# Two-layer gated cross-attention over masked media tokens, with feed-forward and RMS norm

A Trainium2 kernel in raw Bass, and a series of changes to it. Each change is traced through the code, then its result is given.

TensorE, VectorE and ScalarE walk one list of items built by `body_order`: `FIRST` once, `BODY` once per batch but the last, then `LAST`, with the first pairs of a batch computed inside the pass before it. TensorE writes scores to `score_set` and other products to four `aux` banks handed out by `side_banks`; ScalarE turns scores into exponentials in `ring`, and VectorE does maxima, reciprocals and scaling. GpSimd's `sums` adds the blocks of `ring` into `acc`, which TensorE's item `D` reduces to softmax denominators. The sync engine loads inputs and prefetches the next batch's media into `nat0`. Semaphores that only count upward order everything: `upto` waits for `b * PER[name] + k`, and a tail of `Fori` loops, with one batch per lane in each trip, does the feed-forward and second layer.

## The inputs

The reference program's inputs, by name, type and shape:

~~~text
x: float32 [4, 256, 256]
ctx_1024: float32 [4, 1601, 128]
mask_BxS2_bk0: bool [4, 1601]
L0_xattn_ln_q_g: float32 [256]
L0_xattn_ln_q_b: float32 [256]
L0_xattn_Wq: float32 [256, 1024]
L0_xattn_Wkv: float32 [128, 2048]
L0_xattn_Wo: float32 [1024, 256]
L0_xattn_attn_gate: float32 [1]
L0_xattn_ln_ff_g: float32 [256]
L0_xattn_ln_ff_b: float32 [256]
L0_xattn_W1: float32 [256, 1024]
L0_xattn_W2: float32 [1024, 256]
L0_xattn_ff_gate: float32 [1]
L1_xattn_W_mem: float32 [256, 128]
L1_xattn_W_gate: float32 [256, 512]
L1_xattn_b_gate: float32 [256]
L1_xattn_norm_w: float32 [256]
~~~

## The kernel

This version passes the check below. Parts that the changes do not touch are left out, as marked.

~~~python
import concourse.bass as bass
from concourse import mybir
from contextlib import ExitStack
F32 = mybir.dt.float32
F32R = mybir.dt.float32r
U8 = mybir.dt.uint8
ACT = mybir.ActivationFunctionType
ALU = mybir.AluOpType
AX = mybir.AxisListType
P = 128
BIG = 2.0 ** 100
RECIPROCAL_PARTS = 4
PAIRS = 8
KEY_GROUPS = 7
SCORE_STEPS = 8
AHEAD = {"S": PAIRS, "M": PAIRS, "N": PAIRS, "R": PAIRS, "K": PAIRS, "L": PAIRS, "A": PAIRS, "D": PAIRS, "E": PAIRS,
         "F": PAIRS, "V": PAIRS // 2, "G": PAIRS // 2, "O": 1, "H": 1, "T": 1, "B": 1, "C": 1, "P": 1, "X": 1, "Z": 1,
         "W": 1, "I": 1}
FULL_EXTRAS = {2: "G.3", 3: "T.1.0 T.1.1 T.1.2", 4: "T.1.3 T.1.4", 5: "W.1", 6: "G.4", 7: "G.5", 9: "O.0 H.0 G.6"}
COLUMN_EXTRAS = {2: "B.1", 3: "X.1", 4: "C.1 Z.1", 5: "P.1.0 P.1.1", 7: "I.1"}
def items(words):
    return [(w[0],) + tuple(int(n) for n in w.split(".")[1:]) for w in words.split()]
def row_phase(j):
    out = []
    for g in range(KEY_GROUPS):
        out += [("S", j, g), ("M", j + 1, g)]
    return out + [("M", j + 1, SCORE_STEPS - 1)]
def full_phase(j):
    units = range(4) if j % 2 == 0 else range(4, KEY_GROUPS)
    n = j // 2 + 1
    out = [("N", j + 1)] + items(FULL_EXTRAS.get(j, ""))
    for c in range(4):
        out += [("K", j + 2, c), ("L", j + 2, c), ("E", j - 1, c)]
        if c < len(units):
            out.append(("V", n, units[c]))
    return out + [("F", j - 1), ("R", j + 1)]
def column_phase(j):
    return items(COLUMN_EXTRAS.get(j, "")) + [("A", j), ("D", j)]
def body_order():
    return [i for j in range(2, PAIRS + 2) for i in row_phase(j) + full_phase(j) + column_phase(j)]
def first_order(body):
    ahead = [i for i in body if i[1] >= AHEAD[i[0]]]
    early = items("X.1 B.1 Z.1 W.1 G.4 T.1.0 T.1.1 T.1.2 T.1.3 T.1.4 C.1 P.1.0 P.1.1")
    return early + [i for i in ahead if i not in early]
def cross_attention_kernel(nc, x, media, media_mask, ln_q_g, ln_q_b, Wq, Wkv, Wo, attn_gate,
                           ln_ff_g, ln_ff_b, W1, W2, ff_gate, W_mem, W_gate, b_gate, norm_w, out):
    BATCH, TOK, DIM = x.shape
    KEYS, MED = media.shape[1:]
    INNER = Wq.shape[1]
    FF = W1.shape[1]
    HD = 64
    QT = TOK // P
    DT = DIM // P
    FT = FF // P
    KT = -(-KEYS // P)
    TAIL = KEYS - (KT - 1) * P
    GROUPS = -(-KT // 2)
    KPAD = KEYS + KEYS % 2
    assert QT == 2 and DT == 2 and MED == P and TOK == 256 and KT % 2 == 1
    CHUNKS = [(0, 402), (402, 802), (802, 1202), (1202, KPAD)]
    NCH = len(CHUNKS)
    HALVES = [(0, 802), (802, KEYS)]
    LN_EPS, RMS_EPS = 1e-5, 1e-6
    Q_SCALE = HD ** -0.5
    L1_SCALE = float(DIM) ** -0.5
    TURN = 3
    TUNITS = -(-KT // TURN)
    assert (INNER // (2 * HD), GROUPS, NCH * QT, TUNITS) == (PAIRS, KEY_GROUPS, SCORE_STEPS, 5)
    ABANKS = 4
    BODY = body_order()
    FIRST = first_order(BODY)
    LAST = [i for i in BODY if i[1] < AHEAD[i[0]]]
    assert sorted(FIRST) == sorted(i for i in BODY if i[1] >= AHEAD[i[0]])
    USES_BANK = "TWGKVRAOM"
    def side_banks():
        table, n = {}, 0
        for item in BODY:
            if item[0] == "M":
                n += n % 2
            if item[0] in USES_BANK:
                table[item] = n % ABANKS
                n += 2 if item[0] == "M" else 1
        return table
    BANK = side_banks()
    def banks_of(item):
        return [BANK[item] + i for i in range(2 if item[0] == "M" else 1)]
    def back(item):
        return (item[0], item[1] - AHEAD[item[0]]) + item[2:]
    def occupants(order, held):
        table, held = {}, dict(held)
        for item in order:
            if item[0] in USES_BANK:
                table[item] = [held[k] for k in banks_of(item) if k in held]
                for k in banks_of(item):
                    held[k] = item
        return table, held
# ... lines 97 to 100 left out
    IN_LAST, _ = occupants(LAST, held)
# ... lines 102 to 105 left out
    LANES = 2
    assert BATCH % LANES == 0
    with ExitStack() as ctx:
        phase = ExitStack()
        def sb(name, shape, dt=F32):
            return ctx.enter_context(nc.sbuf_tensor(name, shape, dt))
        def ph(name, shape, dt=F32):
            return phase.enter_context(nc.sbuf_tensor(name, shape, dt))
        def sem(name):
            return ctx.enter_context(nc.semaphore(name))
# ... lines 116 to 165 left out
        def lanes(name, shape, dt=F32):
            return [ph(f"{name}{lane}", shape, dt) for lane in range(LANES)]
# ... lines 168 to 188 left out
        psum = ctx.enter_context(nc.psum_tensor("psum", [P, 4096], F32))
# ... lines 190 to 196 left out
        PER = {"media_in": 32,
               "t_full": TUNITS, "w_full": 1, "g_full": PAIRS // 2, "k_full": NCH * PAIRS, "v_full": GROUPS * PAIRS // 2,
               "m_full": 2 * SCORE_STEPS * PAIRS, "r_full": PAIRS, "s_full": 2 * GROUPS * PAIRS, "ad_full": PAIRS,
               "o_full": 1,
               "k_hi": NCH * PAIRS, "v_in": GROUPS * PAIRS // 2, "q_hi": PAIRS // 2, "zt_in": 1, "nm_in": PAIRS,
               "p_ready": GROUPS * PAIRS, "od_in": PAIRS, "mt_hi": 2,
               "k_lo": NCH * PAIRS, "m_max": SCORE_STEPS * PAIRS, "m4_ready": PAIRS, "negl_ready": PAIRS,
               "q_lo": PAIRS // 2, "mt_in": TUNITS, "rec_ready": RECIPROCAL_PARTS * PAIRS, "ot_ready": PAIRS,
               "x1_ready": 1, "mt_mixed": 2, "mt_lo": 2, "inv_ready": 1, "qs_ready": 1, "var_ready": 1, "z_ready": 1,
               "maskrow_ready": 1, "attention_step": 7,
               "acc_done": GROUPS * PAIRS, "rstd_ready": 1}
        NAMES = list(PER) + """norms_in norms_psum norms_ready kv_in wq_in weights_in consts identity kv_hi kv_split
            gates_ready gate_weights_in wmt_psum wmt_ready late_weights_in x0_in x_in mask0_in tail_step""".split()
        LANE_NAMES = """media_in media_t_psum media_hi media_lo pad_ready var_ready rstd_ready z_ready zt_psum zt_ready
            ff1_psum gelu_ready ff2_psum x2_ready x2t_psum x2t_ready gm_psum gm_hi_ready gm_lo_ready l1_scores
            l1_max l1_exp pt_psum pt_act pt_dve u_psum u_ready ctx_psum ctx_ready ct_psum ct_ready gate_psum
            gate_ready fused_ready square_ready ssq_ready rms_ready out_ready out_stored""".split()
        S = {n: sem("s_" + n) for n in NAMES}
        S.update({(n, lane): sem(f"s_{n}_{lane}") for n in LANE_NAMES for lane in range(LANES)})
        TAIL_STEPS = 7 * LANES
        START = {(n, lane): by for n, by in (("u_psum", 1), ("gate_ready", 1), ("out_stored", 16))
                 for lane in range(LANES)}
        def need(eng, name, b, per, k):
            eng.wait_ge(S[name], b * per + (k + START.get(name, 0)))
        def upto(eng, name, b, k):
            if b * PER[name] + k > 0:
                eng.wait_ge(S[name], b * PER[name] + k)
        def emptied(eng, b, item):
            kind, n = item[0], item[1]
            if kind == "K":
                upto(eng, "k_lo", b, n * NCH + item[2] + 1)
            elif kind == "V":
                upto(eng, "v_in", b, n * GROUPS + item[2] + 1)
            elif kind == "M":
                upto(eng, "m_max", b, n * SCORE_STEPS + item[2] + 1)
            elif kind == "T":
                upto(eng, "mt_in", b, n * TUNITS + item[2] + 1)
            elif kind == "R":
                upto(eng, "nm_in", b, n + 1)
            elif kind == "A":
                upto(eng, "od_in", b, n + 1)
            elif kind == "W":
                upto(eng, "zt_in", b, n + 1)
            elif kind == "G":
                upto(eng, "q_lo", b, n + 1)
            elif kind == "O":
                upto(eng, "x1_ready", b, n + 1)
        def split_mm(dst, parts):
            for n, (a, m) in enumerate(parts):
                mm = nc.tensor.matmul(dst, a, m, start=(n == 0), stop=(n == len(parts) - 1))
            return mm
        def rows_of(t):
            return P if t < KT - 1 else TAIL
        def turned(u):
            return u * TURN * P, min((u + 1) * TURN * P, KEYS)
        block = ctx.enter_context(nc.Block())
        @block.sync
        def _(sp):
            for name, value in START.items():
                sp.sem_inc(S[name], value)
            sp.dma_start(xs[:, 0, :, :], x_v[0, :, :, :]).then_inc(S["x0_in"], 16)
            sp.dma_start(mask8[:, 0, :], media_mask[0:1, :].broadcast_to([P, KEYS])).then_inc(S["mask0_in"], 16)
            sp.dma_start(nat0[:, 0:KT - 1, :], media_full[0, :, :, :]).then_inc(S["media_in"], 16)
            sp.dma_start(nat0[0:TAIL, KT - 1, :], media_tail[0, :, :]).then_inc(S["media_in"], 16)
            for i, row in enumerate((ln_q_g, ln_q_b, ln_ff_g, ln_ff_b)):
                sp.dma_start(normrows[i * DT:(i + 1) * DT, :], row.rearrange("(t p) -> t p", p=P))\
                    .then_inc(S["norms_in"], 16)
            sp.dma_start(raw_kv, Wkv).then_inc(S["kv_in"], 16)
            sp.dma_start(wq[:, :, :], Wq.rearrange("(t p) n -> p t n", p=P)).then_inc(S["wq_in"], 16)
            for dst, src in (
                (wo[:, :, :], Wo.rearrange("(t p) n -> p t n", p=P)),
                (gates[:, 0:1], attn_gate.rearrange("(a n) -> a n", a=1).broadcast_to([P, 1])),
                (gates[:, 1:2], ff_gate.rearrange("(a n) -> a n", a=1).broadcast_to([P, 1])),
            ):
                sp.dma_start(dst, src).then_inc(S["weights_in"], 16)
            for i in range(1, BATCH):
                sp.dma_start(xs[:, i, :, :], x_v[i, :, :, :]).then_inc(S["x_in"], 16)
                sp.dma_start(mask8[:, i, :], media_mask[i:i + 1, :].broadcast_to([P, KEYS])).then_inc(S["x_in"], 16)
            for b in range(BATCH - 1):
                upto(sp, "t_full", b, TUNITS)
                sp.dma_start(nat0[:, 0:KT - 1, :], media_full[b + 1, :, :, :]).then_inc(S["media_in"], 16)
                sp.dma_start(nat0[0:TAIL, KT - 1, :], media_tail[b + 1, :, :]).then_inc(S["media_in"], 16)
            upto(sp, "t_full", BATCH - 1, TUNITS)
            upto(sp, "g_full", BATCH - 1, PAIRS // 2)
            upto(sp, "k_full", BATCH - 1, PAIRS * NCH)
            upto(sp, "v_full", BATCH - 1, PAIRS // 2 * GROUPS)
            for dst, src in (
                (raw_wg[:, :, :], W_gate.rearrange("(t p) n -> p t n", p=P)),
                (wm[:, :, :], W_mem.rearrange("(t p) n -> p t n", p=P)),
                (bgate[:, :], b_gate.rearrange("(a n) -> a n", a=1)),
            ):
                sp.dma_start(dst, src).then_inc(S["gate_weights_in"], 16)
            for dst, src in (
                (w1[:, :, :], W1.rearrange("(t p) n -> p t n", p=P)),
                (w2[:, :, :], W2.rearrange("(t p) n -> p t n", p=P)),
                (normw[:, :], norm_w.rearrange("(a n) -> a n", a=1).broadcast_to([P, DIM])),
            ):
                sp.dma_start(dst, src).then_inc(S["late_weights_in"], 16)
            with sp.Fori(0, BATCH // LANES) as it:
                for lane in range(LANES):
                    need(sp, ("u_psum", lane), it, 1, 0)
                    sp.dma_start(nats[lane][:, 0:KT - 1, :], media_full[it * LANES + lane, :, :, :])\
                        .then_inc(S["media_in", lane], 16)
                    sp.dma_start(nats[lane][0:TAIL, KT - 1, :], media_tail[it * LANES + lane, :, :])\
                        .then_inc(S["media_in", lane], 16)
                for lane in range(LANES):
                    need(sp, ("out_ready", lane), it, QT, QT)
                    sp.dma_start(out_v[it * LANES + lane, :, :, :], ress[lane][:, :, :]).then_inc(S["out_stored", lane], 16)
            for lane in range(LANES):
                sp.wait_ge(S["out_stored", lane], 16 * (BATCH // LANES) + START["out_stored", lane])
        @block.gpsimd
        def _(pool):
            nc.gpsimd.memset(ident[:, :], 0.0).then_inc(S["identity"], 1)
            pool.wait_ge(S["identity"], 1)
            nc.gpsimd.affine_select(out=ident[:, :], in_=ident[:, :], compare_op=ALU.not_equal, fill=1.0,
                                    base=0, pattern=[[-1, P]], channel_multiplier=1).then_inc(S["identity"], 1)
            nc.gpsimd.memset(mhalf[:, :], -0.5).then_inc(S["identity"], 1)
            pool.wait_ge(S["identity"], 3)
            def reciprocal_root(lane, done):
                nc.gpsimd.tensor_tensor(rstd[:, lane, :], var[:, lane, :], mhalf[:, :], ALU.pow).then_inc(S[done], 1)
            def sums(b, next_batch):
                for j in range(PAIRS):
                    n0 = j * GROUPS
                    upto(pool, "p_ready", b, n0 + 2)
                    upto(pool, "ad_full", b, j)
                    nc.gpsimd.tensor_tensor(acc[:, :, :, :], ring[:, 0, :, :, :], ring[:, 1, :, :, :], ALU.add)\
                        .then_inc(S["acc_done"], 1)
                    for g in range(2, GROUPS - 1):
                        upto(pool, "p_ready", b, n0 + g + 1)
                        upto(pool, "acc_done", b, n0 + g - 1)
                        nc.gpsimd.tensor_tensor(acc[:, :, :, :], acc[:, :, :, :], ring[:, g, :, :, :], ALU.add)\
                            .then_inc(S["acc_done"], 1)
                    upto(pool, "acc_done", b, n0 + GROUPS - 2)
                    nc.gpsimd.tensor_tensor(acc[:, :, 0, :], acc[:, :, 0, :], acc[:, :, 1, :], ALU.add)\
                        .then_inc(S["acc_done"], 1)
                    upto(pool, "p_ready", b, n0 + GROUPS)
                    upto(pool, "acc_done", b, n0 + GROUPS - 1)
                    nc.gpsimd.tensor_tensor(acc[0:TAIL, :, 0, :], acc[0:TAIL, :, 0, :],
                                            ring[0:TAIL, GROUPS - 1, :, 0, :], ALU.add).then_inc(S["acc_done"], 1)
                    if next_batch and j == 3:
                        upto(pool, "var_ready", b, 2)
                        reciprocal_root(0, "rstd_ready")
            upto(pool, "var_ready", 0, 1)
            reciprocal_root(0, "rstd_ready")
            sums(0, True)
            for b in range(1, BATCH - 1):
                sums(b, True)
            sums(BATCH - 1, False)
            with pool.Fori(0, BATCH // LANES) as it:
                for lane in range(LANES):
                    need(pool, ("var_ready", lane), it, 1, 1)
                    reciprocal_root(lane, ("rstd_ready", lane))
                for lane in range(LANES):
                    need(pool, ("ssq_ready", lane), it, 1, 1)
                    reciprocal_root(lane, ("rms_ready", lane))
        @block.scalar
        def _(act):
            def attention(b, order):
                if order is FIRST:
                    act.wait_ge(S["norms_psum"], 1)
                    nc.scalar.copy(norms[:, :, :], score_set[0][:, 0:4 * DT].rearrange("p (a t) -> p a t", a=4))\
                        .then_inc(S["norms_ready"], 1)
                    act.wait_ge(S["norms_ready"], 1)
                for item in order:
                    kind, n = item[0], item[1]
                    if order is FIRST and item == ("T", 1, 0):
                        act.wait_ge(S["kv_in"], 16)
                        nc.scalar.copy(wk_hi[:, :], raw_kv[:, 0:INNER]).then_inc(S["kv_hi"], 1)
                        nc.scalar.copy(wv_hi[:, :], raw_kv[:, INNER:2 * INNER]).then_inc(S["kv_hi"], 1)
                    if kind in USES_BANK:
                        bank = aux[BANK[item]]
                    if kind == "P":
                        c0, c1 = HALVES[item[2]]
                        upto(act, "mt_mixed", b, 2 * n + item[2] + 1)
                        nc.scalar.copy(mt_hi[:, c0:c1], mt[:, c0:c1]).then_inc(S["mt_hi"], 1)
                    elif kind == "W":
                        upto(act, "w_full", b, n + 1)
                        for t in range(DT):
                            last = nc.scalar.activation(zt[:, t, :], bank[:, t * TOK:(t + 1) * TOK], ACT.Identity,
                                                        scale=norms[:, 0, t:t + 1], bias=norms[:, 1, t:t + 1])
                        last.then_inc(S["zt_in"], 1)
                    elif kind == "G":
                        upto(act, "g_full", b, n + 1)
                        upto(act, "qs_ready", b, n // (PAIRS // 2) + 1)
                        m = 2 * n % PAIRS
                        nc.scalar.activation(q_hi[:, m:m + 2, :], bank.rearrange("p (a q) -> p a q", a=2),
                                             ACT.Copy, scale=qs[:, 0:1]).then_inc(S["q_hi"], 1)
                    elif kind == "K":
                        c0, c1 = CHUNKS[item[2]]
                        upto(act, "k_full", b, n * NCH + item[2] + 1)
                        nc.scalar.copy(k_hi[:, n % 2, c0:c1], bank[:, 0:c1 - c0]).then_inc(S["k_hi"], 1)
                    elif kind == "V":
                        u = item[2]
                        upto(act, "v_full", b, n * GROUPS + u + 1)
                        r = rows_of(2 * u)
                        w = 2 if 2 * u + 1 < KT else 1
                        nc.scalar.copy(v[0:r, n % 2, 2 * u:2 * u + w, :],
                                       bank[0:r, 0:w * 256].rearrange("p (t n) -> p t n", t=w))\
                            .then_inc(S["v_in"], 1)
                    elif kind == "R":
                        upto(act, "r_full", b, n + 1)
                        nc.scalar.copy(nm[:, :], bank[:, 0:TOK]).then_inc(S["nm_in"], 1)
                    elif kind == "D":
                        upto(act, "ad_full", b, n + 1)
                        upto(act, "ot_ready", b, n)
                        nc.scalar.copy(od[:, :], aux[BANK[("A", n)]]).then_inc(S["od_in"], 1)
                    elif kind == "S":
                        g = item[2]
                        m = n * GROUPS + g
                        upto(act, "s_full", b, 2 * (m + 1))
                        if g < GROUPS - 1:
                            nc.scalar.activation(ring[:, g, :, :, :],
                                                 score_set[m % 2].rearrange("p (h i q) -> p h i q", h=2, i=2),
                                                 ACT.Exp).then_inc(S["p_ready"], 1)
                        else:
                            nc.scalar.activation(ring[0:TAIL, g, :, 0, :],
                                                 score_set[m % 2].rearrange("p (h i q) -> p h i q", h=2, i=2)
                                                 [0:TAIL, :, 0, :], ACT.Exp).then_inc(S["p_ready"], 1)
            attention(-1, FIRST)
            act.wait_ge(S["weights_in"], 16 * 3)
            nc.scalar.activation(gates[:, :], gates[:, :], ACT.Tanh).then_inc(S["gates_ready"], 1)
            for b in range(BATCH - 1):
                attention(b, BODY)
            attention(BATCH - 1, LAST)
            act.wait_ge(S["wmt_psum"], 1)
            nc.scalar.copy(wg[:, :, :], wide.rearrange("p (f n) -> p f n", f=2 * DT))
            nc.scalar.copy(wmt[:, :], wide_next[:, 0:DIM]).then_inc(S["wmt_ready"], 1)
            act.wait_ge(S["x1_ready"], BATCH)
            with act.Fori(0, BATCH // LANES) as it:
                for lane in range(LANES):
                    for half, (c0, c1) in enumerate(((0, 1024), (1024, KEYS))):
                        need(act, ("media_t_psum", lane), it, 2, half + 1)
                        nc.scalar.copy(mts_hi[lane][:, c0:c1], lane_psum[lane][:, c0:c1])\
                            .then_inc(S["media_hi", lane], 1)
                for lane in range(LANES):
                    need(act, ("zt_psum", lane), it, 1, 1)
                    for t in range(DT):
                        last = nc.scalar.activation(zts[lane][:, t, :], lane_bank[lane][0][:, t * TOK:(t + 1) * TOK],
                                                    ACT.Identity, scale=norms[:, 2, t:t + 1], bias=norms[:, 3, t:t + 1])
                    last.then_inc(S["zt_ready", lane], 1)
                for lane in range(LANES):
                    for half in range(2):
                        need(act, ("ff1_psum", lane), it, 2, half + 1)
                        nc.scalar.activation(gts[lane][:, 4 * half:4 * half + 4, :],
                                             lane_psum[lane][:, half * 1024:(half + 1) * 1024]
                                             .rearrange("p (c q) -> p c q", c=4),
                                             ACT.Gelu).then_inc(S["gelu_ready", lane], 1)
                for lane in range(LANES):
                    need(act, ("x2t_psum", lane), it, 1, 1)
                    nc.scalar.copy(zts[lane][:, :, :], lane_bank[lane][2].rearrange("p (t q) -> p t q", t=DT))\
                        .then_inc(S["x2t_ready", lane], 1)
                for lane in range(LANES):
                    need(act, ("gm_psum", lane), it, 1, 1)
                    nc.scalar.activation(gms_hi[lane][:, :], lane_bank[lane][3][:, 0:TOK], ACT.Copy, scale=L1_SCALE)\
                        .then_inc(S["gm_hi_ready", lane], 1)
                for t in range(QT):
                    for lane in range(LANES):
                        need(act, ("l1_max", lane), it, QT, t + 1)
                        nc.scalar.activation(p1s[lane][:, t, 0:KEYS], lane_psum[lane][:, 0:KEYS], ACT.Exp,
                                             bias=l1max[lane][:, t:t + 1],
# ... lines 457 to 483 left out
        def _(dve):
# ... lines 485 to 494 left out
            def attention(b, order):
                steps[0] = 0
                def step(instruction):
                    steps[0] += 1
                    instruction.then_inc(S["attention_step"], 1)
                    upto(dve, "attention_step", b, PER["attention_step"] + steps[0])
                for item in order:
# ... lines 502 to 542 left out
                    elif kind == "C":
# ... lines 544 to 546 left out
                        for c0, c1 in HALVES:
                            nc.vector.scalar_tensor_tensor(mt[:, c0:c1], inv8[:, c0:c1], msum[:, 5:6], mt[:, c0:c1],
                                                           ALU.mult, ALU.add).then_inc(S["mt_mixed"], 1)
                    elif kind == "P":
                        c0, c1 = HALVES[item[2]]
# ... lines 552 to 554 left out
                    elif kind == "I":
                        if order is FIRST:
                            dve.wait_ge(S["consts"], 1)
                        upto(dve, "s_full", b, n * PER["s_full"])
                        for r in (slice(32, 64), slice(96, 128)):
                            last = nc.vector.tensor_scalar(maskrow[r, 0:KEYS], inv8[r, :], -BIG, None, ALU.mult)
# ... lines 561 to 573 left out
                    elif kind == "M":
                        c, t = divmod(item[2], QT)
                        c0, c1 = CHUNKS[c]
                        upto(dve, "m_full", b, 2 * (n * SCORE_STEPS + item[2] + 1))
                        nc.vector.tensor_reduce(mx[:, t, :, c], aux_pair[BANK[item] // 2][:, :, 0:min(c1, KEYS) - c0],
                                                axis=AX.X, op=ALU.max).then_inc(S["m_max"], 1)
                    elif kind == "N":
                        upto(dve, "m_max", b, (n + 1) * SCORE_STEPS)
                        nc.vector.tensor_reduce(m4[:, :, :], mx[:, :, :, :], axis=AX.X, op=ALU.max)\
                            .then_inc(S["m4_ready"], 1)
                        upto(dve, "m4_ready", b, n + 1)
                        if order is FIRST:
                            dve.wait_ge(S["consts"], 2)
                        nc.vector.tensor_scalar(negl[:, :, :, 0:HD // 2],
                                                m4[:, :, :].unsqueeze(3).broadcast_to([P, QT, 2, HD // 2]),
                                                -1.0, None, ALU.mult).then_inc(S["negl_ready"], 1)
                    elif kind == "E":
                        i, w = item[2], TOK // RECIPROCAL_PARTS
                        if i == 0:
                            upto(dve, "od_in", b, n + 1)
                        nc.vector.reciprocal(rec[:, i * w:(i + 1) * w], od[:, TOK + i * w:TOK + (i + 1) * w])\
                            .then_inc(S["rec_ready"], 1)
                    elif kind == "F":
                        upto(dve, "rec_ready", b, (n + 1) * RECIPROCAL_PARTS)
                        if n == PAIRS:
                            upto(dve, "o_full", b, 1)
                        nc.vector.tensor_tensor(ot[:, n % PAIRS, :], od[:, 0:TOK], rec[:, :], ALU.mult)\
                            .then_inc(S["ot_ready"], 1)
                    elif kind == "H":
                        upto(dve, "o_full", b, n + 1)
                        for t in range(QT):
                            last = nc.vector.scalar_tensor_tensor(
                                xs[:, b, t, :], aux[BANK[("O", n)]][:, t * DIM:(t + 1) * DIM], gates[:, 0:1],
                                xs[:, b, t, :], ALU.mult, ALU.add)
                        last.then_inc(S["x1_ready"], 1)
                assert steps[0] in (0, PER["attention_step"]), steps[0]
            attention(-1, FIRST)
            dve.wait_ge(S["x_in"], 32 * (BATCH - 1))
            dve.wait_ge(S["gates_ready"], 1)
            for b in range(BATCH - 1):
                attention(b, BODY)
            attention(BATCH - 1, LAST)
            dve.wait_ge(S["x1_ready"], BATCH)
            for lane in range(LANES):
                nc.vector.memset(mts_hi[lane][:, KEYS:KPAD].bitcast(F32), 0.0)
                nc.vector.memset(mts_lo[lane][:, KEYS:KPAD].bitcast(F32), 0.0).then_inc(S["pad_ready", lane], 1)
            with dve.Fori(0, BATCH // LANES) as it:
                steps[0] = 0
                def step(instruction):
                    steps[0] += 1
                    instruction.then_inc(S["tail_step"], 1)
                    dve.wait_ge(S["tail_step"], it * TAIL_STEPS + steps[0])
                for lane in range(LANES):
# ... lines 627 to 632 left out
                    step(last)
                    nc.vector.tensor_scalar(var[:, lane, :], mv[:, lane, :, 1], LN_EPS, None, ALU.add)\
                        .then_inc(S["var_ready", lane], 1)
                for lane in range(LANES):
                    need(dve, ("rstd_ready", lane), it, 1, 1)
                    for t in range(QT):
                        last = nc.vector.tensor_scalar(zs[lane][:, t, :], xs[:, it * LANES + lane, t, :],
# ... lines 640 to 682 left out
                for lane in range(LANES):
# ... lines 684 to 686 left out
                    step(nc.vector.tensor_tensor(fused, gate, cxs[lane][:, :, :], ALU.mult))
                    nc.vector.tensor_tensor(fused, fused, x2s[lane][:, :, :], ALU.add).then_inc(S["fused_ready", lane], 1)
                for lane in range(LANES):
                    need(dve, ("square_ready", lane), it, 1, 1)
# ... lines 691 to 703 left out
        def _(pe):
            mm = nc.tensor.matmul
            HEAD_ROWS = (slice(0, HD), slice(HD, P))
            pe.wait_ge(S["identity"], 3)
            def transpose_tokens(dst, src):
                for t in range(DT):
                    for q in range(QT):
                        last = nc.tensor.transpose(dst[:, t * TOK + q * P:t * TOK + (q + 1) * P],
                                                   src[:, q, t * P:(t + 1) * P], ident[:, :])
                return last
            def attention(b, order):
# ... lines 715 to 719 left out
                for item in order:
# ... lines 721 to 784 left out
                    elif kind == "S":
                        g = item[2]
                        m = n * GROUPS + g
                        if g == 0:
# ... lines 789 to 791 left out
                            if n == PAIRS:
                                upto(pe, "maskrow_ready", b, 2)
                        upto(pe, "p_ready", b, m - 1)
                        tiles = range(2 * g, min(2 * g + 2, KT))
                        for i, t in enumerate(tiles):
# ... lines 797 to 809 left out
                    elif kind == "A":
                        if n % 2 == 0:
                            upto(pe, "v_in", b, (n // 2 + 1) * GROUPS)
                        for t in range(KT):
                            g, i = divmod(t, 2)
                            if i == 0:
                                upto(pe, "p_ready", b, n * GROUPS + g + 1)
                            r = rows_of(t)
                            for h in range(2):
                                d0 = (n % 2) * P + h * HD
                                mm(bank[h * HD:(h + 1) * HD, 0:TOK], v[0:r, (n // 2) % 2, t, d0:d0 + HD],
                                   ring[0:r, g, h, i, :], start=(t == 0), stop=(t == KT - 1))
                    elif kind == "D":
                        if order is LAST and n == PAIRS - 1:
                            pe.wait_ge(S["gate_weights_in"], 16 * 3)
                            for f in range(2 * DT):
                                for t in range(DT):
                                    nc.tensor.transpose(wide[:, f * DIM + t * P:f * DIM + (t + 1) * P],
                                                        raw_wg[:, t, f * P:(f + 1) * P], ident[:, :])
                            for t in range(DT):
                                last = nc.tensor.transpose(wide_next[:, t * P:(t + 1) * P], wm[:, t, :], ident[:, :])
                            last.then_inc(S["wmt_psum"], 1)
                        upto(pe, "acc_done", b, (n + 1) * GROUPS)
                        bank = aux[BANK[("A", n)]]
                        for h in range(2):
                            last = mm(bank[h * HD:(h + 1) * HD, TOK:2 * TOK], ones[:, 0:HD],
                                      acc[:, h, 0, :], start=True, stop=True)
                        last.then_inc(S["ad_full"], 1)
                    elif kind == "O":
                        upto(pe, "ot_ready", b, PAIRS)
                        for t in range(QT):
                            for i in range(PAIRS):
                                last = mm(bank[:, t * DIM:(t + 1) * DIM], ot[:, i, t * P:(t + 1) * P], wo[:, i, :],
                                          start=(i == 0), stop=(i == PAIRS - 1))
                        last.then_inc(S["o_full"], 1)
            attention(-1, FIRST)
            pe.wait_ge(S["weights_in"], 16 * 3)
            for b in range(BATCH - 1):
                attention(b, BODY)
            attention(BATCH - 1, LAST)
            pe.wait_ge(S["wmt_ready"], 1)
            pe.wait_ge(S["x1_ready"], BATCH)
            with pe.Fori(0, BATCH // LANES) as it:
                for lane in range(LANES):
                    need(pe, ("gate_ready", lane), it, 1, 0)
                    need(pe, ("media_in", lane), it, 32, 32)
                    for t in range(KT):
# ... lines 857 to 948 left out
_INS = ['x', 'ctx_1024', 'mask_BxS2_bk0', 'L0_xattn_ln_q_g', 'L0_xattn_ln_q_b', 'L0_xattn_Wq', 'L0_xattn_Wkv',
        'L0_xattn_Wo', 'L0_xattn_attn_gate', 'L0_xattn_ln_ff_g', 'L0_xattn_ln_ff_b', 'L0_xattn_W1', 'L0_xattn_W2',
        'L0_xattn_ff_gate', 'L1_xattn_W_mem', 'L1_xattn_W_gate', 'L1_xattn_b_gate', 'L1_xattn_norm_w']
def kernel(**inputs):
# ... lines 953 to 958 left out
    for name in _INS:
        a = _np.ascontiguousarray(inputs[name])
        arrays[f"in_{name}_dram"] = a
        args.append(nc.dram_tensor(f"in_{name}_dram", a.shape, _mybir.dt.from_np(a.dtype), kind="ExternalInput").ap())
    shape = inputs['x'].shape
    args.append(nc.dram_tensor("out_0_dram", shape, _mybir.dt.float32, kind="ExternalOutput").ap())
# ... lines 965 to 968 left out
~~~

## The check

Each version is built for the chip and then run in the instruction-level simulator with its race detector on. The run must end, and the outputs must be finite and agree with the reference within bounds. A version can fail by a data race (a PSUM bank conflict among them), a semaphore race, a deadlock, NaN or inf, wrong values, a read of memory that it has not written, or a refusal by the build. The simulator fills memory that was never written with NaN and refuses most reads of bytes that still belong to an earlier tile.

## Change 1, to the kernel above

~~~diff
--- before.py
+++ after.py
@@ -13,7 +13,7 @@
 PAIRS = 8
 KEY_GROUPS = 7
 SCORE_STEPS = 8
-AHEAD = {"S": PAIRS, "M": PAIRS, "N": PAIRS, "R": PAIRS, "K": PAIRS, "L": PAIRS, "A": PAIRS, "D": PAIRS, "E": PAIRS,
+AHEAD = {"S": PAIRS, "M": PAIRS, "N": PAIRS, "R": PAIRS, "K": PAIRS, "L": PAIRS, "U": PAIRS, "A": PAIRS, "D": PAIRS, "E": PAIRS,
          "F": PAIRS, "V": PAIRS // 2, "G": PAIRS // 2, "O": 1, "H": 1, "T": 1, "B": 1, "C": 1, "P": 1, "X": 1, "Z": 1,
          "W": 1, "I": 1}
 FULL_EXTRAS = {2: "G.3", 3: "T.1.0 T.1.1 T.1.2", 4: "T.1.3 T.1.4", 5: "W.1", 6: "G.4", 7: "G.5", 9: "O.0 H.0 G.6"}
@@ -35,7 +35,7 @@
             out.append(("V", n, units[c]))
     return out + [("F", j - 1), ("R", j + 1)]
 def column_phase(j):
-    return items(COLUMN_EXTRAS.get(j, "")) + [("A", j), ("D", j)]
+    return [("U", j)] + items(COLUMN_EXTRAS.get(j, "")) + [("A", j), ("D", j)]
 def body_order():
     return [i for j in range(2, PAIRS + 2) for i in row_phase(j) + full_phase(j) + column_phase(j)]
 def first_order(body):
@@ -204,7 +204,7 @@
                "q_lo": PAIRS // 2, "mt_in": TUNITS, "rec_ready": RECIPROCAL_PARTS * PAIRS, "ot_ready": PAIRS,
                "x1_ready": 1, "mt_mixed": 2, "mt_lo": 2, "inv_ready": 1, "qs_ready": 1, "var_ready": 1, "z_ready": 1,
                "maskrow_ready": 1, "attention_step": 7,
-               "acc_done": GROUPS * PAIRS, "rstd_ready": 1}
+               "acc_done": (GROUPS - 2) * PAIRS, "acc_folded": PAIRS, "acc_ready": PAIRS, "rstd_ready": 1}
         NAMES = list(PER) + """norms_in norms_psum norms_ready kv_in wq_in weights_in consts identity kv_hi kv_split
             gates_ready gate_weights_in wmt_psum wmt_ready late_weights_in x0_in x_in mask0_in tail_step""".split()
         LANE_NAMES = """media_in media_t_psum media_hi media_lo pad_ready var_ready rstd_ready z_ready zt_psum zt_ready
@@ -316,23 +316,16 @@
                 nc.gpsimd.tensor_tensor(rstd[:, lane, :], var[:, lane, :], mhalf[:, :], ALU.pow).then_inc(S[done], 1)
             def sums(b, next_batch):
                 for j in range(PAIRS):
-                    n0 = j * GROUPS
+                    n0, a0 = j * GROUPS, j * (GROUPS - 2)
                     upto(pool, "p_ready", b, n0 + 2)
                     upto(pool, "ad_full", b, j)
                     nc.gpsimd.tensor_tensor(acc[:, :, :, :], ring[:, 0, :, :, :], ring[:, 1, :, :, :], ALU.add)\
                         .then_inc(S["acc_done"], 1)
                     for g in range(2, GROUPS - 1):
                         upto(pool, "p_ready", b, n0 + g + 1)
-                        upto(pool, "acc_done", b, n0 + g - 1)
+                        upto(pool, "acc_done", b, a0 + g - 1)
                         nc.gpsimd.tensor_tensor(acc[:, :, :, :], acc[:, :, :, :], ring[:, g, :, :, :], ALU.add)\
                             .then_inc(S["acc_done"], 1)
-                    upto(pool, "acc_done", b, n0 + GROUPS - 2)
-                    nc.gpsimd.tensor_tensor(acc[:, :, 0, :], acc[:, :, 0, :], acc[:, :, 1, :], ALU.add)\
-                        .then_inc(S["acc_done"], 1)
-                    upto(pool, "p_ready", b, n0 + GROUPS)
-                    upto(pool, "acc_done", b, n0 + GROUPS - 1)
-                    nc.gpsimd.tensor_tensor(acc[0:TAIL, :, 0, :], acc[0:TAIL, :, 0, :],
-                                            ring[0:TAIL, GROUPS - 1, :, 0, :], ALU.add).then_inc(S["acc_done"], 1)
                     if next_batch and j == 3:
                         upto(pool, "var_ready", b, 2)
                         reciprocal_root(0, "rstd_ready")
@@ -587,6 +580,14 @@
                         nc.vector.tensor_scalar(negl[:, :, :, 0:HD // 2],
                                                 m4[:, :, :].unsqueeze(3).broadcast_to([P, QT, 2, HD // 2]),
                                                 -1.0, None, ALU.mult).then_inc(S["negl_ready"], 1)
+                    elif kind == "U":
+                        upto(dve, "acc_done", b, (n + 1) * (GROUPS - 2))
+                        nc.vector.tensor_tensor(acc[:, :, 0, :], acc[:, :, 0, :], acc[:, :, 1, :], ALU.add)\
+                            .then_inc(S["acc_folded"], 1)
+                        upto(dve, "p_ready", b, (n + 1) * GROUPS)
+                        upto(dve, "acc_folded", b, n + 1)
+                        nc.vector.tensor_tensor(acc[0:TAIL, :, 0, :], acc[0:TAIL, :, 0, :],
+                                                ring[0:TAIL, GROUPS - 1, :, 0, :], ALU.add).then_inc(S["acc_ready"], 1)
                     elif kind == "E":
                         i, w = item[2], TOK // RECIPROCAL_PARTS
                         if i == 0:
@@ -829,7 +830,7 @@
                             for t in range(DT):
                                 last = nc.tensor.transpose(wide_next[:, t * P:(t + 1) * P], wm[:, t, :], ident[:, :])
                             last.then_inc(S["wmt_psum"], 1)
-                        upto(pe, "acc_done", b, (n + 1) * GROUPS)
+                        upto(pe, "acc_ready", b, n + 1)
                         bank = aux[BANK[("A", n)]]
                         for h in range(2):
                             last = mm(bank[h * HD:(h + 1) * HD, TOK:2 * TOK], ones[:, 0:HD],
~~~

This change moves the last two additions into `acc` from the GpSimd function `sums` to a new VectorE item `U`, and splits `acc_done` into `acc_done`, `acc_folded` and `acc_ready`. Two things are to be checked: whether the increments and waits on `acc_done` agree at `GROUPS - 2` per pair, and whether `ring` and `acc` stay unwritten by later pairs until `U` and `D` have read them.

Per pair, `sums` now issues one add of blocks 0 and 1 and four for `g` in `range(2, GROUPS - 1)`: five increments of `acc_done`. `PER["acc_done"]` is 40 per batch and `a0` steps by 5. The wait for `a0 + g - 1` covers the add before it, and `U` waits for all five: pair 0 is `n` = 8 with `b` = -1, giving 45 - 40 = 5. The counts agree.

`U` folds after that wait, then waits for `acc_folded` before its second add; the Trainium skill's VectorE page says that program order alone does not make a read after write on that engine safe, and that a semaphore does. `p_ready` at `(n + 1) * GROUPS` covers the tail block.

TensorE's `D` waits for `acc_ready` and increments `ad_full` on its last matmul. By the skill's TensorE page matmuls end in program order, so `A`'s reads of `ring` are over as well. ScalarE's `D` waits for that `ad_full` before the next pair's `S` writes `ring`, and GpSimd waits for the same count before rewriting `acc`. Both buffers hold until read.

Verdict: it passes the check.

Result: the version passed the check.

## Change 2, to the kernel above

This one passes the check and is taken as given; a later change starts from it.

~~~diff
--- before.py
+++ after.py
@@ -219,7 +219,10 @@
         def need(eng, name, b, per, k):
             eng.wait_ge(S[name], b * per + (k + START.get(name, 0)))
         def upto(eng, name, b, k):
-            if b * PER[name] + k > 0:
+            if not isinstance(b, int):
+                assert k > 0, (name, k)
+                eng.wait_ge(S[name], b * PER[name] + k)
+            elif b * PER[name] + k > 0:
                 eng.wait_ge(S[name], b * PER[name] + k)
         def emptied(eng, b, item):
             kind, n = item[0], item[1]
@@ -318,7 +321,10 @@
                 for j in range(PAIRS):
                     n0 = j * GROUPS
                     upto(pool, "p_ready", b, n0 + 2)
-                    upto(pool, "ad_full", b, j)
+                    if j or isinstance(b, int):
+                        upto(pool, "ad_full", b, j)
+                    else:
+                        pool.wait_ge(S["ad_full"], b * PER["ad_full"])
                     nc.gpsimd.tensor_tensor(acc[:, :, :, :], ring[:, 0, :, :, :], ring[:, 1, :, :, :], ALU.add)\
                         .then_inc(S["acc_done"], 1)
                     for g in range(2, GROUPS - 1):
@@ -415,7 +421,7 @@
             attention(-1, FIRST)
             act.wait_ge(S["weights_in"], 16 * 3)
             nc.scalar.activation(gates[:, :], gates[:, :], ACT.Tanh).then_inc(S["gates_ready"], 1)
-            for b in range(BATCH - 1):
+            with act.Fori(0, BATCH - 1) as b:
                 attention(b, BODY)
             attention(BATCH - 1, LAST)
             act.wait_ge(S["wmt_psum"], 1)
@@ -610,7 +616,7 @@
             attention(-1, FIRST)
             dve.wait_ge(S["x_in"], 32 * (BATCH - 1))
             dve.wait_ge(S["gates_ready"], 1)
-            for b in range(BATCH - 1):
+            with dve.Fori(0, BATCH - 1) as b:
                 attention(b, BODY)
             attention(BATCH - 1, LAST)
             dve.wait_ge(S["x1_ready"], BATCH)
@@ -844,7 +850,7 @@
                         last.then_inc(S["o_full"], 1)
             attention(-1, FIRST)
             pe.wait_ge(S["weights_in"], 16 * 3)
-            for b in range(BATCH - 1):
+            with pe.Fori(0, BATCH - 1) as b:
                 attention(b, BODY)
             attention(BATCH - 1, LAST)
             pe.wait_ge(S["wmt_ready"], 1)
~~~

## Change 3, on top of change 1

~~~diff
--- before.py
+++ after.py
@@ -21,10 +21,10 @@
 def items(words):
     return [(w[0],) + tuple(int(n) for n in w.split(".")[1:]) for w in words.split()]
 def row_phase(j):
-    out = []
-    for g in range(KEY_GROUPS):
-        out += [("S", j, g), ("M", j + 1, g)]
-    return out + [("M", j + 1, SCORE_STEPS - 1)]
+    out = [("M", j + 1, 0), ("S", j, 0), ("M", j + 1, 1)]
+    for g in range(1, KEY_GROUPS):
+        out += [("M", j + 1, g + 1), ("S", j, g)]
+    return out
 def full_phase(j):
     units = range(4) if j % 2 == 0 else range(4, KEY_GROUPS)
     n = j // 2 + 1
~~~

This change reorders `row_phase` so that the `M` items of pair `j + 1` run further ahead of the `S` items of pair `j`. Two things are to be checked: whether the waits among `M`, `S` and their consumers still form no cycle across the engines, and whether `BANK` and the `emptied` waits still protect each `aux` bank until its earlier occupant has been read.

A row now lists `M` 0, `S` 0, `M` 1, then `M` `g + 1` ahead of `S` `g` for `g` from 1 to 6: still eight `M` and seven `S`. ScalarE has no branch for `M`, and VectorE's `M` waits only for `m_full`; it is TensorE's issue order that moves. There `S` waits for `p_ready` at `m - 1`, the exponential of two groups earlier. `M` 0 or `M` 1 may displace `A` of pair `j - 1`, whose `od_in` comes from ScalarE's `D`, the last entry of the preceding column phase. `N` of `j + 1` and `U` of `j` stand after the whole row. These waits all point to earlier entries of one list, so they close no circle.

`side_banks` counts only kinds in `"TWGKVRAOM"`, which has no `S`. The `M` items keep their order 0 to 7 with no other bank user between them, so `BANK` and the tables of `occupants` come out identical. Step `s` from 2 on reuses the bank pair of step `s - 2`, and `emptied` asks for `m_max` at `n * 8 + s - 1`, set by the `tensor_reduce` that read it. Each bank stays protected.

Verdict: it passes the check.

Result: the version passed the check.

## Change 4, on top of change 2

~~~diff
--- before.py
+++ after.py
@@ -275,7 +275,7 @@
             for i in range(1, BATCH):
                 sp.dma_start(xs[:, i, :, :], x_v[i, :, :, :]).then_inc(S["x_in"], 16)
                 sp.dma_start(mask8[:, i, :], media_mask[i:i + 1, :].broadcast_to([P, KEYS])).then_inc(S["x_in"], 16)
-            for b in range(BATCH - 1):
+            with sp.Fori(0, BATCH - 1) as b:
                 upto(sp, "t_full", b, TUNITS)
                 sp.dma_start(nat0[:, 0:KT - 1, :], media_full[b + 1, :, :, :]).then_inc(S["media_in"], 16)
                 sp.dma_start(nat0[0:TAIL, KT - 1, :], media_tail[b + 1, :, :]).then_inc(S["media_in"], 16)
@@ -345,7 +345,7 @@
             upto(pool, "var_ready", 0, 1)
             reciprocal_root(0, "rstd_ready")
             sums(0, True)
-            for b in range(1, BATCH - 1):
+            with pool.Fori(1, BATCH - 1) as b:
                 sums(b, True)
             sums(BATCH - 1, False)
             with pool.Fori(0, BATCH // LANES) as it:
~~~

This change turns the sync engine's media prefetch loop and GpSimd's middle loop over `sums` into `Fori` loops. Two things are to be checked: whether each `upto` that `sums` calls with a runtime `b` has a positive `k` and waits for the same count as before, and whether the DMAs into `nat0` read batch `b + 1` only after `t_full` shows the previous batch consumed.

With `b` from `pool.Fori(1, BATCH - 1)`, `sums` takes the direct branch at `j` = 0: `wait_ge(S["ad_full"], b * PER["ad_full"])`, at least 8. For `j` from 1 the argument is `j`. The others are positive too: `p_ready` from `n0 + 2`, `acc_done` from `n0 + 1`, `var_ready` 2. Integer `b` of 1 or more gave the same sums, and the trips 1 to `BATCH - 2` match `range`. Each call adds 7 x 8 = 56 to `acc_done`, which is `PER["acc_done"]`; `sums(0, True)` before the loop supplies the base that `b` = 1 expects. GpSimd's tail loop already waits for runtime counts through `need`.

On the sync engine `upto` gets `k` = `TUNITS` = 5, so it waits for `5 * b + 5`. `FIRST` holds five `T` items, and every pass of `BODY` five more, so that count closes batch `b`. Both DMAs into `nat0` stand after the wait in the loop, and add 32 to `media_in`, as `PER` says. Their source `b + 1` is a runtime index of the kind that `media_full[it * LANES + lane, :, :, :]` already uses on this engine.

Verdict: it passes the check.

Result: the version passed the check.

## Change 5, on top of change 3

~~~diff
--- before.py
+++ after.py
@@ -323,9 +323,16 @@
                         .then_inc(S["acc_done"], 1)
                     for g in range(2, GROUPS - 1):
                         upto(pool, "p_ready", b, n0 + g + 1)
-                        upto(pool, "acc_done", b, a0 + g - 1)
+                        upto(pool, "acc_done", b, n0 + g - 1)
                         nc.gpsimd.tensor_tensor(acc[:, :, :, :], acc[:, :, :, :], ring[:, g, :, :, :], ALU.add)\
                             .then_inc(S["acc_done"], 1)
+                    upto(pool, "acc_done", b, n0 + GROUPS - 2)
+                    nc.gpsimd.tensor_tensor(acc[:, :, 0, :], acc[:, :, 0, :], acc[:, :, 1, :], ALU.add)\
+                        .then_inc(S["acc_done"], 1)
+                    upto(pool, "p_ready", b, n0 + GROUPS)
+                    upto(pool, "acc_done", b, n0 + GROUPS - 1)
+                    nc.gpsimd.tensor_tensor(acc[0:TAIL, :, 0, :], acc[0:TAIL, :, 0, :],
+                                            ring[0:TAIL, GROUPS - 1, :, 0, :], ALU.add).then_inc(S["acc_done"], 1)
                     if next_batch and j == 3:
                         upto(pool, "var_ready", b, 2)
                         reciprocal_root(0, "rstd_ready")
~~~

This change adds the two closing additions into `acc` to GpSimd's `sums`, with `acc_done` waits counted from `n0`, and leaves the VectorE item `U` in place. Two things are to be checked: whether the `acc_done` increments per pair agree with `PER["acc_done"]` and every wait on it, and whether each part of `ring` enters `acc` exactly once, with the accesses of both engines ordered.

Per pair, `sums` now issues one opening add, four in the loop, the fold and the tail add: seven increments of `acc_done`. `PER["acc_done"]` remains `(GROUPS - 2) * PAIRS`, 40 per batch against 56 made, and `U` still waits for multiples of 5. Pair 1's `U` waits for 10, which pair 0's seven and three adds of pair 1 already reach. The counts disagree, but this needs a second pair; pair 0 meets another fault first.

For pair 0, `U` has `n` = 8 and `b` = -1, so VectorE waits for `acc_done` at 45 - 40 = 5, then adds `acc[:, :, 1, :]` into `acc[:, :, 0, :]`. GpSimd's fold waits for `n0 + GROUPS - 2`, also 5, and does the same add in place. The fifth increment releases both. `sums` never waits for `acc_folded` or `acc_ready`; its `ad_full` wait stands only before a pair's first add.

GpSimd's fold therefore reads `acc` with no order against VectorE's write of it: a data race. Even in sequence, the second half and the tail block would enter `acc` twice.

Verdict: it fails with a data race.

Result: the version failed with a data race.

~~~text
RaceCondition: Single-core race (core 0)
READ(acc) without proper synchronization with prior op WRITE(acc) which is DVE instruction #71, but this READ is only synchronized with DVE instructions through #61.
Prior Instruction I-2232 : DVE TensorTensor wait:S[s_acc_done]>=5 out=[dt.float32@acc_set:[[1024, 128], [512, 2], [1, 256]]] in=[dt.float32@acc_set:[[1024, 128], [512, 2], [1, 256]], dt.float32@acc_set+256:[[1024, 128], [512, 2], [1, 256]]] op=AluOpType.add  update:S[s_acc_folded]++1
Current Instruction I-173 :  PL TensorTensor wait:S[s_acc_done]>=5 out=[dt.float32@acc_set:[[1024, 128], [512, 2], [1, 256]]] in=[dt.float32@acc_set:[[1024, 128], [512, 2], [1, 256]], dt.float32@acc_set+256:[[1024, 128], [512, 2], [1, 256]]] op=AluOpType.add  update:S[s_acc_done]++1
~~~
